# A change to a kernel

A Trainium2 kernel in raw Bass. Each change is traced through the code before it is run; then its result is given, and at the end why.

## The inputs

From the reference program:

~~~python
kernel_name = 'mk_adj_preln_d1_adj_r2_35d757'
~~~

The reference program's inputs, by name, type and shape:

~~~text
x: float32 [64, 128, 512]
adj: float32 [64, 128, 128]
L0_gnn_n2e_q_w: float32 [512, 512]
L0_gnn_n2e_q_b: float32 [512]
L0_gnn_n2e_k_w: float32 [512, 512]
L0_gnn_n2e_k_b: float32 [512]
L0_gnn_n2e_v_w: float32 [512, 512]
L0_gnn_n2e_v_b: float32 [512]
L0_gnn_e2n_q_w: float32 [512, 512]
L0_gnn_e2n_q_b: float32 [512]
L0_gnn_e2n_k_w: float32 [512, 512]
L0_gnn_e2n_k_b: float32 [512]
L0_gnn_e2n_v_w: float32 [512, 512]
L0_gnn_e2n_v_b: float32 [512]
L0_gnn_norm1_g: float32 [512]
L0_gnn_norm1_b: float32 [512]
L0_gnn_norm2_g: float32 [512]
L0_gnn_norm2_b: float32 [512]
L0_gnn_norm3_g: float32 [512]
L0_gnn_norm3_b: float32 [512]
L0_gnn_ffn_w1: float32 [2048, 512]
L0_gnn_ffn_b1: float32 [2048]
L0_gnn_ffn_w2: float32 [512, 2048]
L0_gnn_ffn_b2: float32 [512]
~~~

## The kernel

This version passes the check below. Parts that the changes do not touch are left out, as marked.

~~~python
from contextlib import ExitStack
import concourse.bass as bass
from concourse import mybir
F32 = mybir.dt.float32
F32R = mybir.dt.float32r
BF16 = mybir.dt.bfloat16
ALU = mybir.AluOpType
ACT = mybir.ActivationFunctionType
AX = mybir.AxisListType
P = 128
D = 512
KT = D // P
H = 8
HD = D // H
HU = H // 2
HV = HD + 1
GB = 4
# ... lines 18 to 21 left out
SCALE = HD ** -0.5
MASKED = -1e30
# ... lines 24 to 78 stand in the diff
            out.append(("load_h", 0, 1))
            if not last:
                out.extend([("load_x", 0), ("load_x", 1)])
# ... lines 82 to 91 left out
        if not last and u == 15:
            out.append(("keep_stats",))
        if layer == 0 and v in (4, 6):
# ... lines 95 to 129 stand in the diff
    eng.wait_ge(sem, value)
def wait_alone(eng, sem, value):
    if isinstance(value, int) and value <= 0:
        return
    eng.wait_ge(sem, value)
    eng.nop(nofuse=True)
def attention_pass(nc, x, adj, w, cols, rows_in, n2):
    ngroups = x.shape[0] // GB
    W_ORDER = ["q", "k", "v", "q2", "ek", "ev"]
    COL = {"q": 0, "k": 1, "q2": 2, "ek": 3, "g1": 4, "b1": 5}
    x_v = x.rearrange("(g b) p d -> g b p d", b=GB)
    n2_v = n2.rearrange("(g b) p d -> g b p d", b=GB)
    adj_v = adj.rearrange("(g b) i j -> g i b j", b=GB)
    def graph(view, g, b):
        if isinstance(g, int):
            return view[g, b]
        return view[bass.ds(g, 1), b].rearrange("o p d -> (o p) d")
    ctx = ExitStack()
    with ctx:
        def sb(name, shape, dt=F32):
            return ctx.enter_context(nc.sbuf_tensor(name, shape, dt))
        def sem(name):
            return ctx.enter_context(nc.semaphore(name))
        w_hi = {k: sb(f"w_{k}_hi", [P, KT, D], F32R) for k in W_ORDER}
        w_lo = {k: sb(f"w_{k}_lo", [P, KT, D], F32R) for k in W_ORDER}
        hT_hi, hT_lo = sb("hT_hi", [P, KT, R], F32R), sb("hT_lo", [P, KT, R], F32R)
        eT_hi, eT_lo = sb("eT_hi", [P, KT, R], F32R), sb("eT_lo", [P, KT, R], F32R)
        proj = {k: sb(f"proj_{k}", [P, KT, R]) for k in ("q", "k", "q2", "ek")}
# ... lines 158 to 166 stand in the diff
        mask = sb("mask", [P, GB, P], BF16)
        ident = sb("ident", [P, P])
        ident_b = sb("ident_b", [P, P], BF16)
# ... lines 170 to 179 stand in the diff
        ps_probT, ps_turn = bank[6], bank[7]
        s_const = sem("s_const")
# ... lines 182 to 186 left out
        s_fold = sem("s_fold")
        s_whi, s_wlo = sem("s_whi"), sem("s_wlo")
        s_adj = sem("s_adj")
        s_mask = sem("s_mask")
        s_xin = [sem(f"s_xin{i}") for i in range(2)]
        s_hin = [sem(f"s_hin{i}") for i in range(2)]
        s_hagain = sem("s_hagain")
        s_scores, s_peak, s_shift, s_exp = sem("s_scores"), sem("s_peak"), sem("s_shift"), sem("s_exp")
        s_pt, s_pt_evac = sem("s_pt"), sem("s_pt_evac")
        s_av, s_recip, s_norm, s_add = sem("s_av"), sem("s_recip"), sem("s_norm"), sem("s_add")
        s_tile = sem("s_tile")
        s_evac = [sem(f"s_evac{i}") for i in range(2)]
        s_turn, s_turn_hi, s_turn_lo = sem("s_turn"), sem("s_turn_hi"), sem("s_turn_lo")
# ... lines 200 to 208 stand in the diff
        def parity_heads(ap, par):
            return ap.rearrange("p (j two d) -> p two j d", two=2, d=HD)[:, par]
# ... lines 211 to 217 left out
        def _(sp):
            def load_x(g, b):
                sp.dma_start(x_row[b % 2][:, :], graph(x_v, g, b)).then_inc(s_xin[b % 2], 16)
            def load_h(g, b):
                sp.dma_start(h_row[b % 2][:, :], graph(x_v, g, b)).then_inc(s_hin[b % 2], 16)
            def load_adj(g):
# ... lines 224 to 253 stand in the diff
                        unit = 8 * layer + 2 * b - 3
                        wait_alone(sp, s_add, g * UNITS + unit + 1 if not (first and unit < 0) else 0)
                        load_h(g + 1 if layer == 2 else g, b)
                    elif step[0] == "load_adj":
# ... lines 258 to 271 stand in the diff
            nc.gpsimd.memset(ident_b[:, :], 0.0).then_inc(s_ident0, 1)
            nc.gpsimd.memset(neg_half[:, :], -0.5).then_inc(s_ident0, 1)
# ... lines 274 to 280 left out
            def norm_factors(n, mv, var, rstd, shift, s_mv, s_var, s_rstd, s_ln):
                wait_alone(pool, s_mv, n + 1)
                nc.gpsimd.tensor_scalar(var[:, :], mv[:, 1:2], LN_EPS, None, ALU.add).then_inc(s_var, 1)
                pool.wait_ge(s_var, n + 1)
                nc.gpsimd.tensor_tensor(rstd, var[:, :], neg_half[:, :], ALU.pow).then_inc(s_rstd, 1)
                wait_alone(pool, s_rstd, n + 1)
                nc.gpsimd.tensor_scalar(shift, mv[:, 0:1], rstd, -1.0, ALU.mult, ALU.mult).then_inc(s_ln, 1)
            def ln_x(n, b):
                norm_factors(n, mv_x[:, b % 2, :], var_x, ln_next[:, b, 0:1], ln_next[:, b, 1:2],
                             s_mv_x, s_var_x, s_rstd_x, s_ln_x)
# ... lines 291 to 301 stand in the diff
                        b = step[2]
                        gg = g + step[1]
                        wait_alone(pool, s_scores, (gg - 1) * UNITS + 8 + 2 * b + 2)
# ... lines 305 to 311 left out
                    elif step[0] == "add_h":
                        u = step[1]
                        b, par = (u % 8) // 2, u % 2
# ... lines 315 to 333 stand in the diff
                wait(act, s_turn, no + 1)
                nc.scalar.activation(dst[:, :, b * P:(b + 1) * P], ps_turn[:, :].rearrange("p (k r) -> p k r", k=KT),
                                     ACT.Copy).then_inc(s_turn_hi, 1)
            def split_hi(i):
                if i < 4:
                    act.wait_ge(s_stage[i % 2], 16 * (i // 2 + 1))
                else:
                    act.wait_ge(s_fold, i - 3)
                nc.scalar.activation(w_hi[W_ORDER[i]][:, :, :], (proj["q2"], proj["ek"])[i % 2][:, :, :],
                                     ACT.Copy).then_inc(s_whi, 1)
            def evac(no, t):
                kind, m = TILE_KIND[t]
                if kind in ("v", "ev"):
                    return
                wait(act, s_tile, no + 1)
                nc.scalar.activation(proj[kind][:, m, :], ps_tile[t % 2][:, :], ACT.Identity,
                                     bias=col[:, COL[kind], m:m + 1]).then_inc(s_evac[t % 2], 1)
            def keep():
# ... lines 352 to 375 stand in the diff
                        pt_evac(g * UNITS + step[1], step[1] % UNITS)
                    elif step[0] == "h_again":
                        layer, b = step[1:]
                        act.wait_ge(s_hin[b % 2], g * 64 + 16 * (2 * layer + b // 2 + 1))
                        act.wait_ge(s_keep, g + 1)
                        nc.scalar.activation(h_row[b % 2][:, :], h_row[b % 2][:, :], ACT.Relu, bias=ln_cur[:, b, 1:2],
                                             scale=ln_cur[:, b, 0:1]).then_inc(s_hagain, 1)
                    elif step[0] == "exp":
                        u = step[1]
                        act.wait_ge(s_shift, g * UNITS + u + 1)
                        nc.scalar.activation(prob[u % 2][:, :], prob[u % 2][:, :], ACT.Exp, scale=SCALE).then_inc(s_exp, 1)
                    elif step[0] == "evac":
                        evac(g * TILES + (PRO_TILES + step[1]), step[1])
                    elif step[0] == "apply":
                        apply(g * 8 + 4 * step[1] + step[2], step[2])
# ... lines 391 to 400 stand in the diff
        def _(dve):
# ... lines 402 to 418 stand in the diff
                nc.vector.tensor_tensor(lo[:, :, b * P:(b + 1) * P], ps_turn[:, :].rearrange("p (k r) -> p k r", k=KT),
                                        hi[:, :, b * P:(b + 1) * P].bitcast(F32), ALU.subtract).then_inc(s_turn_lo, 1)
            def split_lo(i):
# ... lines 422 to 430 left out
                        nc.vector.tensor_tensor(bias_row["ev"][:, :], ps_av[1][:, :], bias_row["ev"][:, :],
                                                ALU.add).then_inc(s_bias, 1)
# ... lines 433 to 437 left out
                nc.vector.tensor_tensor(w_lo[k][:, :, :], stage[:, :, :], w_hi[k][:, :, :].bitcast(F32),
                                        ALU.subtract).then_inc(s_wlo, 1)
            def evac(no, t):
                kind, b = TILE_KIND[t]
                if kind not in ("v", "ev"):
                    return
                wait(dve, s_tile, no + 1)
# ... lines 445 to 483 stand in the diff
                        n = g * UNITS + u
                        src = ps_scores[u % 2][:, :].rearrange("p (j k) -> p j k", j=HU)
                        dve.wait_ge(s_scores, n + 1)
                        nc.vector.tensor_reduce(peak[:, u % 2, :], src, AX.X, ALU.max).then_inc(s_peak, 1)
# ... lines 488 to 497 left out
                    elif step[0] == "ln_row":
                        layer, b = step[1:]
                        ln_rows(g * 8 + 4 * layer + b, b, g * UNITS + 8 * layer + 2 * b + 1)
# ... lines 501 to 507 stand in the diff
        @block.tensor
        def _(pe):
            def turn(no, src, ready, count):
                wait(pe, ready, count)
                wait(pe, s_turn_lo, no)
                for k in range(KT):
                    last = nc.tensor.transpose(ps_turn[:, k * P:(k + 1) * P], src[:, k * P:(k + 1) * P], ident[:, :])
                last.then_inc(s_turn, 1)
            def half_tile(g, t, part):
                kind, m = TILE_KIND[t]
                hi, lo = (eT_hi, eT_lo) if kind in ("ek", "ev") else (hT_hi, hT_lo)
                if part == 0:
                    wait(pe, s_evac[t % 2], g * (TILES // 2) + (PRO_TILES // 2 + t // 2))
                for k in range(2 * part, 2 * part + 2):
                    for a, c in (("hi", "hi"), ("hi", "lo"), ("lo", "hi")):
# ... lines 523 to 528 left out
                        last = nc.tensor.matmul(ps_tile[t % 2][:, :], lhsT, rhs, start=(k == 0 and a + c == "hihi"),
                                                stop=(k == KT - 1 and a == "lo"))
                if part == 1:
# ... lines 532 to 554 stand in the diff
            def transpose_probs(n, u):
                pe.wait_ge(s_exp, n + 1)
                wait(pe, s_pt_evac, n)
# ... lines 558 to 560 left out
            def attend(g, n, u):
                layer, b, par = (u % UNITS) // 8, (u % 8) // 2, u % 2
                pe.wait_ge(s_pt_evac, n + 1)
                wait(pe, s_norm, n - 1)
                if layer == 0 and u % UNITS < 2:
                    wait_tile(pe, g - 1, TILE_OF[("v", 2)])
                    wait_tile(pe, g - 1, TILE_OF[("v", 3)])
# ... lines 568 to 574 stand in the diff
                for step in steps_of_group(first, last):
                    if step[0] == "scores":
                        u = step[1]
                        layer, b, par = u // 8, (u % 8) // 2, u % 2
# ... lines 579 to 596 left out
                        half = slice(HD * par, HD * (par + 1))
# ... lines 598 to 605 left out
                    elif step[0] == "half":
                        t, part = step[1:]
# ... lines 608 to 621 stand in the diff
def ffn_steps(g_first, g_last, prep):
    out = []
    for t in range(FT):
# ... lines 625 to 627 left out
        if t or not g_first:
            out.append(("down", t - 1))
# ... lines 630 to 643 stand in the diff
            at = (8, 10, 12, 14) if not g_first else (15, 15, 15, 15)
            out.extend([("turn", b) for b in range(GB) if at[b] == t])
    return out
def ffn_pass(nc, n2, x, w1, w2, cols, rows_in, out):
    cols_n, cols_b = cols
    ngroups = x.shape[0] // GB
    x_v = x.rearrange("(g b) p d -> g b p d", b=GB)
    n2_v = n2.rearrange("(g b) p d -> g b p d", b=GB)
# ... lines 652 to 654 left out
    def graph(view, g, b):
        if isinstance(g, int):
            return view[g, b]
        return view[bass.ds(g, 1), b].rearrange("o p d -> (o p) d")
    ctx = ExitStack()
    with ctx:
        def sb(name, shape, dt=F32):
            return ctx.enter_context(nc.sbuf_tensor(name, shape, dt))
        def sem(name):
            return ctx.enter_context(nc.semaphore(name))
        w1_hi, w1_lo = sb("w1_hi", [P, KT, DF], F32R), sb("w1_lo", [P, KT, DF], F32R)
        w2_hi, w2_lo = sb("w2_hi", [P, FT, D], F32R), sb("w2_lo", [P, FT, D], F32R)
# ... lines 667 to 673 stand in the diff
        gain2, shift2 = sb("gain2", [P, D]), sb("shift2", [P, D])
        gain3, shift3 = sb("gain3", [P, D]), sb("shift3", [P, D])
        bias_down = act_f[1]
        col = sb("fcol", [P, 2, KT])
# ... lines 678 to 680 left out
        st = sb("fst", [P, 2, 6])
        mv = sb("fmv", [P, 2, 2])
        var = sb("fvar", [P, 1])
        ln = sb("fln", [P, 2, 2])
        bank = [ctx.enter_context(nc.psum_tensor(f"fbank{i}", [P, 512], F32)) for i in range(8)]
        ps_up, ps_down, ps_turn, ps_vec = bank[0:2], bank[2:6], bank[6], bank[7]
        s_const = sem("f_const")
        s_ident0, s_ident = sem("f_ident0"), sem("f_ident")
        s_shift2 = sem("f_shift2")
        s_w1in = [sem(f"f_w1in{i}") for i in range(2)]
        s_w2in = [sem(f"f_w2in{i}") for i in range(2)]
# ... lines 692 to 698 stand in the diff
        s_down = sem("f_down")
        s_sum = sem("f_sum")
        s_bn, s_mv, s_var, s_rstd, s_ln = (sem(f"f_{n}") for n in ("bn", "mv", "var", "rstd", "ln"))
        s_apply, s_gain3, s_xb, s_out = sem("f_apply"), sem("f_gain3"), sem("f_xb"), sem("f_out")
        s_store = [sem(f"f_store{b}") for b in range(GB)]
# ... lines 704 to 715 left out
        def _(sp):
# ... lines 717 to 723 stand in the diff
                sp.dma_start(stage1[t % 2], w1_v[t]).then_inc(s_w1in[t % 2], 16)
                sp.dma_start(stage2[t % 2], w2_v[t]).then_inc(s_w2in[t % 2], 16)
            def store(g, par, b):
                wait_alone(sp, s_out, g * GB + (b + 1))
                sp.dma_start(graph(out_v, g, b), n_row[par][:, b, :]).then_inc(s_store[b], 16)
# ... lines 729 to 737 left out
            def body(g, par, first, last):
                for step in ffn_steps(first, last, first):
                    if step[0] == "prep":
                        load_weights(step[1])
                    elif step[0] == "load_n2":
                        b = step[1]
                        if first:
                            sp.wait_ge(s_wlo, 2 * FT)
                        else:
# ... lines 747 to 762 stand in the diff
        def _(pool):
# ... lines 764 to 768 left out
            pool.wait_ge(s_const, 16 * 7)
# ... lines 770 to 776 left out
            def finish(g, par, b):
                n = g * GB + b
                wait_alone(pool, s_mv, n + 1)
                nc.gpsimd.tensor_scalar(var[:, :], mv[:, b % 2, 1:2], LN_EPS, None, ALU.add).then_inc(s_var, 1)
                pool.wait_ge(s_var, n + 1)
                if not (isinstance(g, int) and n < 2):
                    pool.wait_ge(s_apply, n - 1)
                nc.gpsimd.tensor_tensor(ln[:, b % 2, 0:1], var[:, :], neg_half[:, :], ALU.pow).then_inc(s_rstd, 1)
# ... lines 785 to 797 stand in the diff
                for step in ffn_steps(first, last, first):
                    if step[0] == "turn":
# ... lines 800 to 808 stand in the diff
                act.wait_ge(s_turn, n + 1)
                nc.scalar.activation(nT_hi[par][:, :, b * P:(b + 1) * P], ps_turn[:, :].rearrange("p (k r) -> p k r", k=KT),
                                     ACT.Copy).then_inc(s_turn_hi, 1)
            def prep_hi(t):
                act.wait_ge(s_fold, t + 1)
                nc.scalar.activation(w1_hi[:, :, t * P:(t + 1) * P], stage1[t % 2], ACT.Copy).then_inc(s_whi, 1)
                act.wait_ge(s_w2in[t % 2], 16 * (t // 2 + 1))
                nc.scalar.activation(w2_hi[:, t, :], stage2[t % 2], ACT.Copy).then_inc(s_whi, 1)
            def apply(n, par, b):
                act.wait_ge(s_ln, n + 1)
                nc.scalar.activation(n_row[par][:, b, :], n_row[par][:, b, :], ACT.Identity, bias=ln[:, b % 2, 1:2],
                                     scale=ln[:, b % 2, 0:1]).then_inc(s_apply, 1)
# ... lines 821 to 849 left out
        def _(dve):
            def turn_lo(n, par, b):
                dve.wait_ge(s_turn_hi, n + 1)
                nc.vector.tensor_tensor(nT_lo[par][:, :, b * P:(b + 1) * P], ps_turn[:, :].rearrange("p (k r) -> p k r", k=KT),
                                        nT_hi[par][:, :, b * P:(b + 1) * P].bitcast(F32), ALU.subtract).then_inc(s_turn_lo, 1)
# ... lines 855 to 865 left out
            def stats(g, n, par, b):
                if not (isinstance(n, int) and n < 2):
                    dve.wait_ge(s_ln, n - 1)
                dve.wait_ge(s_sum, n + 1)
                nc.vector.bn_stats(st[:, b % 2, :], n_row[par][:, b, :]).then_inc(s_bn, 1)
                wait_alone(dve, s_bn, n + 1)
                nc.vector.bn_aggr(mv[:, b % 2, :], st[:, b % 2, :]).then_inc(s_mv, 1)
            def add_residual(g, par, b):
                n = g * GB + b
# ... lines 875 to 880 stand in the diff
                if b < 2:
                    prep(b)
            def body(g, par, first, last):
                for step in ffn_steps(first, last, first):
# ... lines 885 to 896 left out
                    elif step[0] == "add_res":
# ... lines 898 to 910 stand in the diff
                pe.wait_ge(s_n2in[b], g * 16 + 16)
                wait(pe, s_turn_lo, n)
                for k in range(KT):
                    last = nc.tensor.transpose(ps_turn[:, k * P:(k + 1) * P], n_row[par][:, b, k * P:(k + 1) * P], ident[:, :])
                last.then_inc(s_turn, 1)
# ... lines 916 to 967 left out
def kernel(**inputs):
# ... lines 969 to 985 left out
    rows = ("n2e_v_b", "e2n_v_b", "norm2_g", "norm2_b", "ffn_b2", "norm3_g", "norm3_b")
# ... lines 987 to 992 left out
    n2 = nc.dram_tensor("n2_scratch", shape, _mybir.dt.float32, kind="Internal").ap()
# ... lines 994 to 1000 left out
~~~

## The check

Each version is built for the chip and then run in the instruction-level simulator with its race detector on. The run must end, and the outputs must be finite and agree with the reference within bounds. A version can fail by a data race, a semaphore race, a deadlock, NaN or inf, wrong values, a read of memory that it has not written, or a refusal by the build. The simulator fills memory that was never written with NaN and refuses most reads of bytes that still belong to an earlier tile. The race detector takes semaphore waits and drains, with what follows from them, as order. Queue order serves between TensorE's matmuls and transposes, except in the row-tile case below; on another engine it does not order a compute instruction's write after an earlier compute instruction's read, whatever the distance. It also counts as data races, when nothing orders them, two engines on one PSUM bank and 32-partition quadrant, reads included; two matmuls from different row tiles of one tiling mode into one bank and quadrant; and two Pool instructions in which different Q7 cores both read or both write the same 16 partitions, the cores being counted from each operand's start partition. A wait on an engine's compute instruction covers its earlier compute instructions. Most reads of SBUF or PSUM bytes last written under another tensor's name are refused, padding included.

## Change 1, to the kernel above

~~~diff
--- before.py
+++ after.py
@@ -24,55 +24,59 @@
 UNITS = 4 * GB
 TILES = 24
 PRO_TILES = 12
-TILE_KIND = ([("q2", m) for m in range(KT)] + [("ev", 0), ("ev", 1), ("ev", 2)]
+TILE_KIND = ([("q2", 0), ("q2", 1), ("q2", 2), ("ev", 0), ("q2", 3), ("ev", 1), ("ev", 2)]
              + [("ek", m) for m in range(KT)] + [("ev", 3)]
              + [(w, m) for m in range(KT) for w in ("q", "k")] + [("v", b) for b in range(GB)])
 TILE_OF = {k: t for t, k in enumerate(TILE_KIND)}
+HALVES_L0 = (1,) * 8
+HALVES_L1 = (3,) * 8
 TRANSPOSES = 8
 def steps_of_group(first, last):
-    halves = [("half", t, s) for t in range(TILES) for s in range(2)]
     out = []
-    def tile(kind, idx, parts=(0, 1)):
-        for s in parts:
-            out.append(("half", TILE_OF[(kind, idx)], s))
-            if s == 1:
-                out.append(("evac", TILE_OF[(kind, idx)]))
+    def halves(lo, hi):
+        for n in range(lo, hi):
+            out.append(("half", n // 2, n % 2))
+            if n % 2 == 1:
+                out.append(("evac", n // 2))
+    def tile(kind, idx):
+        t = TILE_OF[(kind, idx)]
+        halves(2 * t, 2 * t + 2)
     def finish(u):
         out.extend([("pt", u), ("pt_evac", u)])
     def values(u):
         out.extend([("av", u), ("norm", u), ("add_h", u)])
     for u in range(UNITS):
         layer, v = divmod(u, 8)
-        b = v // 2
         out.extend([("scores", u), ("shift", u)])
         prev = u - 1 if u else -1
         has_prev = u not in (0, 8) or (u == 0 and not first)
+        if v % 2 == 0:
+            b = v // 2 - 2
+            if b >= 0:
+                out.append(("apply", layer, b))
+            elif layer == 0 and not first:
+                out.append(("apply", -1, b + 4))
         if has_prev:
             finish(prev)
+        out.append(("exp", u))
         if v % 2 == 0:
-            out.append(("h_again", layer, b))
-        out.append(("exp", u))
+            out.append(("h_again", layer, v // 2))
+        if not last and u in (5, 7):
+            out.append(("relu_x", (u - 5) // 2))
+        if v in (3, 5, 7):
+            out.append(("ln_row", layer, (v - 3) // 2))
+        if u == 1 and not first:
+            out.append(("ln_row", -1, 3))
         if u == 0 and not first:
             out.append(("mask", 0, 3))
-        if u == 1:
-            if not first:
-                out.extend([("ln_row", -1, 3), ("apply", -1, 3)])
-            if not last:
-                out.append(("load_adj",))
-        if v in (3, 5, 7):
-            out.extend([("ln_row", layer, (v - 3) // 2), ("apply", layer, (v - 3) // 2)])
+        if u == 1 and not last:
+            out.append(("load_adj",))
         if not last and u in (4, 6):
-            out.extend([("ln_x", (u - 4) // 2), ("relu_x", (u - 4) // 2)])
+            out.append(("ln_x", (u - 4) // 2))
         if layer == 0:
-            for h in halves[u:u + 1]:
-                out.append(h)
-                if h[2] == 1:
-                    out.append(("evac", h[1]))
+            halves(sum(HALVES_L0[:v]), sum(HALVES_L0[:v + 1]))
         elif not last:
-            for h in halves[24 + 3 * v:27 + 3 * v]:
-                out.append(h)
-                if h[2] == 1:
-                    out.append(("evac", h[1]))
+            halves(24 + sum(HALVES_L1[:v]), 24 + sum(HALVES_L1[:v + 1]))
         if has_prev:
             values(prev)
         if u == 0:
@@ -95,35 +99,33 @@
             out.extend([("t_edge", v // 2 - 2), ("t_evac", "edge", v // 2 - 2)])
         if u == 7:
             finish(7)
-            tile("ev", 0, (0,))
+            out.append(("apply", 0, 2))
+            halves(8, 9)
             values(7)
+            halves(9, 10)
             out.append(("load_h", 1, 1))
-            out.append(("ln_row", 0, 3))
-            tile("ev", 0, (1,))
-            out.extend([("t_edge", 2), ("t_evac", "edge", 2)])
+            out.extend([("t_edge", 2), ("t_evac", "edge", 2), ("ln_row", 0, 3)])
             tile("ev", 1)
-            out.append(("apply", 0, 3))
             if not last:
                 out.extend([("t_h", 0), ("t_evac", "h", 0), ("load_x", 2)])
-            tile("ev", 2, (0,))
+            out.append(("apply", 0, 3))
+            halves(12, 13)
             out.extend([("t_edge", 3), ("t_evac", "edge", 3)])
-            tile("ev", 2, (1,))
+            halves(13, 14)
             tile("ek", 0)
             if not last:
                 out.extend([("t_h", 1), ("t_evac", "h", 1), ("load_x", 3), ("ln_x", 2), ("relu_x", 2)])
             tile("ek", 1)
+            if not last:
+                out.extend([("ln_x", 3), ("relu_x", 3)])
             tile("ek", 2)
             if not last:
-                out.extend([("t_h", 2), ("t_evac", "h", 2), ("ln_x", 3), ("relu_x", 3)])
+                out.extend([("t_h", 2), ("t_evac", "h", 2)])
             tile("ek", 3)
             if not last:
                 out.extend([("t_h", 3), ("t_evac", "h", 3)])
             tile("ev", 3)
     return out
-def transpose_index(kind, b, last):
-    if last:
-        return b
-    return {"edge": (0, 1, 2, 4), "h": (3, 5, 6, 7)}[kind][b]
 def wait(eng, sem, value):
     if isinstance(value, int) and value <= 0:
         return
@@ -158,9 +160,9 @@
         val = {k: sb(f"val_{k}", [P, GB, H, HV]) for k in ("v", "ev")}
         h_row = [sb(f"h_row{i}", [P, D]) for i in range(2)]
         x_row = [sb(f"x_row{i}", [P, D]) for i in range(2)]
-        row = [sb(f"row{i}", [P, D]) for i in range(2)]
+        row = [sb(f"row{i}", [P, D]) for i in range(GB)]
         prob = [sb(f"prob{i}", [P, HU * P]) for i in range(2)]
-        probT = [sb(f"probT{i}", [P, HU * P]) for i in range(2)]
+        probT = sb("probT", [P, HU * P])
         bias_row = {"v": sb("bias_v", [P, D]), "ev": sb("bias_ev", [P, D])}
         col = sb("col", [P, 6, KT])
         adj_in = sb("adj_in", [P, GB, P])
@@ -170,10 +172,10 @@
         neg_half = sb("neg_half", [P, 1])
         peak = sb("peak", [P, 2, HU])
         recip = sb("recip", [P, 2, HU])
-        st_row, st_x = sb("st_row", [P, 6]), sb("st_x", [P, 6])
-        mv_row, mv_x = sb("mv_row", [P, 2, 2]), sb("mv_x", [P, 2, 2])
+        st_row, st_x = sb("st_row", [P, GB, 6]), sb("st_x", [P, 2, 6])
+        mv_row, mv_x = sb("mv_row", [P, GB, 2]), sb("mv_x", [P, 2, 2])
         var_row, var_x = sb("var_row", [P, 1]), sb("var_x", [P, 1])
-        ln_row = sb("ln_row", [P, 2, 2])
+        ln_row = sb("ln_row", [P, GB, 2])
         ln_next, ln_cur = sb("ln_next", [P, GB, 2]), sb("ln_cur", [P, GB, 2])
         bank = [ctx.enter_context(nc.psum_tensor(f"bank{i}", [P, 512], F32)) for i in range(8)]
         ps_scores, ps_tile, ps_av = bank[0:2], bank[2:4], bank[4:6]
@@ -200,9 +202,12 @@
         s_bn_row, s_mv_row, s_var_row, s_rstd_row, s_ln_row = (sem(f"s_{n}_row") for n in ("bn", "mv", "var", "rstd", "ln"))
         s_bn_x, s_mv_x, s_var_x, s_rstd_x, s_ln_x = (sem(f"s_{n}_x") for n in ("bn", "mv", "var", "rstd", "ln"))
         s_apply, s_relu, s_keep = sem("s_apply"), sem("s_relu"), sem("s_keep")
-        s_store = [sem(f"s_store{i}") for i in range(2)]
-        def turn_no(g, kind, b, last):
-            return GB + TRANSPOSES * g + transpose_index(kind, b, last)
+        s_store = [sem(f"s_store{i}") for i in range(GB)]
+        def turn_no(g, kind, b):
+            order = {"edge": (0, 1, 2, 4), "h": (3, 5, 6, 7)}[kind]
+            if isinstance(g, int) and g == ngroups - 1:
+                order = range(GB)
+            return GB + TRANSPOSES * g + order[b]
         def wait_tile(eng, g, t):
             wait(eng, s_evac[t % 2], (PRO_TILES + TILES * g) // 2 + t // 2 + 1 if isinstance(g, int)
                  else g * (TILES // 2) + (PRO_TILES // 2 + t // 2 + 1))
@@ -224,30 +229,32 @@
                 src = adj_v[g] if isinstance(g, int) else adj_v[bass.ds(g, 1)].rearrange("o i b j -> (o i) b j")
                 sp.dma_start(adj_in[:, :, :], src).then_inc(s_adj, 16)
             def store_n2(g, b):
-                sp.dma_start(graph(n2_v, g, b), row[b % 2][:, :]).then_inc(s_store[b % 2], 16)
+                wait_alone(sp, s_store[(b - 1) % GB], (g + (1 if b else 0)) * 16)
+                sp.dma_start(graph(n2_v, g, b), row[b][:, :]).then_inc(s_store[b], 16)
             load_x(0, 0)
             load_x(0, 1)
-            sp.dma_start(col[:, :, :], cols).then_inc(s_const, 16)
-            for k, src in zip(("v", "ev"), rows_in):
-                sp.dma_start(bias_row[k][:, :], src.partition_broadcast(P)).then_inc(s_const, 16)
-            load_adj(0)
+            for b in (2, 3):
+                sp.dma_start(h_row[b % 2][:, :], graph(x_v, 0, b)).then_inc(s_xin[b % 2], 16)
             stage = (proj["q2"], proj["ek"])
             for i, k in enumerate(W_ORDER):
                 if i >= 2:
                     sp.wait_ge(s_wlo, i - 1)
                 sp.dma_start(stage[i % 2][:, :, :], w[k].rearrange("(k p) n -> p k n", p=P)).then_inc(s_stage[i % 2], 16)
-                if i < 2:
-                    sp.wait_ge(s_turn, i + 1)
-                    load_x(0, i + 2)
+                if i == 1:
+                    sp.dma_start(col[:, :, :], cols).then_inc(s_const, 16)
+                    for kk, src in zip(("v", "ev"), rows_in):
+                        sp.dma_start(bias_row[kk][:, :], src.partition_broadcast(P)).then_inc(s_const, 16)
+                    load_adj(0)
+            sp.wait_ge(s_turn, 4)
             load_h(0, 0)
             def body(g, first, last):
                 for step in steps_of_group(first, last):
                     if step[0] == "load_x":
                         b = step[1]
                         if b < 2:
-                            wait_alone(sp, s_turn, 4 if first else turn_no(g - 1, "h", b + 2, False) + 1)
+                            wait_alone(sp, s_turn, 4 if first else turn_no(g - 1, "h", b + 2) + 1)
                         else:
-                            wait_alone(sp, s_turn, turn_no(g, "h", b - 2, False) + 1)
+                            wait_alone(sp, s_turn, turn_no(g, "h", b - 2) + 1)
                         load_x(g + 1, b)
                     elif step[0] == "load_h":
                         layer, b = step[1:]
@@ -258,14 +265,15 @@
                         wait_alone(sp, s_mask, g * GB + GB)
                         load_adj(g + 1)
                     elif step[0] == "apply" and step[1] != 0:
-                        gg, b = (g, step[2]) if step[1] == 1 else (g - 1, 3)
+                        gg, b = (g if step[1] == 1 else g - 1), step[2]
                         wait_alone(sp, s_apply, gg * 8 + 4 + b + 1)
                         store_n2(gg, b)
             run_groups(sp, body)
-            sp.wait_ge(s_apply, 8 * ngroups)
-            store_n2(ngroups - 1, 3)
-            for i in range(2):
-                sp.wait_ge(s_store[i], 16 * 2 * ngroups)
+            for b in (2, 3):
+                sp.wait_ge(s_apply, 8 * (ngroups - 1) + 4 + b + 1)
+                store_n2(ngroups - 1, b)
+            for b in range(GB):
+                sp.wait_ge(s_store[b], 16 * ngroups)
         @block.gpsimd
         def _(pool):
             nc.gpsimd.memset(ident[:, :], 0.0).then_inc(s_ident0, 1)
@@ -291,11 +299,12 @@
             def ln_rows(n, b):
                 if not (isinstance(n, int) and n < 2):
                     wait_alone(pool, s_apply, n - 1)
-                norm_factors(n, mv_row[:, b % 2, :], var_row, ln_row[:, b % 2, 0:1], ln_row[:, b % 2, 1:2],
+                norm_factors(n, mv_row[:, b, :], var_row, ln_row[:, b, 0:1], ln_row[:, b, 1:2],
                              s_mv_row, s_var_row, s_rstd_row, s_ln_row)
             for b in range(GB):
+                ln_x(b, b)
+            for b in range(GB):
                 make_mask(0, b)
-                ln_x(b, b)
             def body(g, first, last):
                 for step in steps_of_group(first, last):
                     if step[0] == "mask":
@@ -315,19 +324,19 @@
                         n = g * UNITS + u
                         pool.wait_ge(s_norm, n + 1)
                         pool.wait_ge(s_hagain, g * 8 + u // 2 + 1)
-                        out = parity_heads(row[b % 2][:, :], par)
+                        out = parity_heads(row[b][:, :], par)
                         nc.gpsimd.tensor_tensor(out, out, parity_heads(h_row[b % 2][:, :], par), ALU.add).then_inc(s_add, 1)
             run_groups(pool, body)
             n = ngroups * UNITS - 1
             pool.wait_ge(s_norm, n + 1)
-            out = parity_heads(row[1][:, :], 1)
+            out = parity_heads(row[3][:, :], 1)
             nc.gpsimd.tensor_tensor(out, out, parity_heads(h_row[1][:, :], 1), ALU.add).then_inc(s_add, 1)
             ln_rows(ngroups * 8 - 1, 3)
         @block.scalar
         def _(act):
-            def relu_x(n, b):
+            def relu_x(n, b, rows=x_row):
                 act.wait_ge(s_ln_x, n + 1)
-                nc.scalar.activation(x_row[b % 2][:, :], x_row[b % 2][:, :], ACT.Relu, bias=ln_next[:, b, 1:2],
+                nc.scalar.activation(rows[b % 2][:, :], rows[b % 2][:, :], ACT.Relu, bias=ln_next[:, b, 1:2],
                                      scale=ln_next[:, b, 0:1]).then_inc(s_relu, 1)
             def turn_hi(no, kind, b):
                 dst = hT_hi if kind == "h" else eT_hi
@@ -352,24 +361,26 @@
                 nc.scalar.activation(ln_cur[:, :, :], ln_next[:, :, :], ACT.Copy).then_inc(s_keep, 1)
             def apply(n, b):
                 act.wait_ge(s_ln_row, n + 1)
-                nc.scalar.activation(row[b % 2][:, :], row[b % 2][:, :], ACT.Identity, bias=ln_row[:, b % 2, 1:2],
-                                     scale=ln_row[:, b % 2, 0:1]).then_inc(s_apply, 1)
+                nc.scalar.activation(row[b][:, :], row[b][:, :], ACT.Identity, bias=ln_row[:, b, 1:2],
+                                     scale=ln_row[:, b, 0:1]).then_inc(s_apply, 1)
+            for b in range(GB):
+                relu_x(b, b, x_row if b < 2 else h_row)
+                if b:
+                    turn_hi(b - 1, "h", b - 1)
+            turn_hi(GB - 1, "h", GB - 1)
+            split_hi(0)
+            split_hi(1)
+            keep()
             act.wait_ge(s_const, 48)
-            for b in range(GB):
-                relu_x(b, b)
-                turn_hi(b, "h", b)
-                if b < 2:
-                    split_hi(b)
-            keep()
-            split_hi(2)
-            split_hi(3)
             for t in range(TILES - PRO_TILES, TILES):
                 evac(t - PRO_TILES, t)
+                if t - (TILES - PRO_TILES) in (1, 3):
+                    split_hi((t - (TILES - PRO_TILES)) // 2 + 2)
             split_hi(4)
             split_hi(5)
             def pt_evac(n, u):
                 act.wait_ge(s_pt, n + 1)
-                nc.scalar.activation(probT[u % 2][:, :], ps_probT[:, :], ACT.Copy).then_inc(s_pt_evac, 1)
+                nc.scalar.activation(probT[:, :], ps_probT[:, :], ACT.Copy).then_inc(s_pt_evac, 1)
             def body(g, first, last):
                 for step in steps_of_group(first, last):
                     if step[0] == "pt_evac":
@@ -391,10 +402,11 @@
                     elif step[0] == "relu_x":
                         relu_x(g * GB + (GB + step[1]), step[1])
                     elif step[0] == "t_evac":
-                        turn_hi(turn_no(g, step[1], step[2], last), step[1], step[2])
+                        turn_hi(turn_no(g, step[1], step[2]), step[1], step[2])
                     elif step[0] == "keep_stats":
                         keep()
             run_groups(act, body)
+            apply(ngroups * 8 - 2, 2)
             pt_evac(ngroups * UNITS - 1, UNITS - 1)
             apply(ngroups * 8 - 1, 3)
         @block.vector
@@ -402,17 +414,17 @@
             for k in ("v", "ev"):
                 last_ones = nc.vector.memset(val[k][:, :, :, HD:HV], 1.0).then_inc(s_ones, 1)
             def stats(n, src, st, mv, s_bn, s_mv):
-                nc.vector.bn_stats(st[:, :], src).then_inc(s_bn, 1)
+                nc.vector.bn_stats(st, src).then_inc(s_bn, 1)
                 wait_alone(dve, s_bn, n + 1)
-                nc.vector.bn_aggr(mv, st[:, :]).then_inc(s_mv, 1)
-            def ln_x(g, n, b):
+                nc.vector.bn_aggr(mv, st).then_inc(s_mv, 1)
+            def ln_x(g, n, b, rows=x_row):
                 dve.wait_ge(s_xin[b % 2], g * 32 + 16 * (b // 2 + 1))
                 if not (isinstance(n, int) and n < 2):
                     dve.wait_ge(s_ln_x, n - 1)
-                stats(n, x_row[b % 2][:, :], st_x, mv_x[:, b % 2, :], s_bn_x, s_mv_x)
+                stats(n, rows[b % 2][:, :], st_x[:, b % 2, :], mv_x[:, b % 2, :], s_bn_x, s_mv_x)
             def ln_rows(n, b, unit_no):
                 dve.wait_ge(s_add, unit_no + 1)
-                stats(n, row[b % 2][:, :], st_row, mv_row[:, b % 2, :], s_bn_row, s_mv_row)
+                stats(n, row[b][:, :], st_row[:, b, :], mv_row[:, b, :], s_bn_row, s_mv_row)
             def turn_lo(no, kind, b):
                 hi, lo = (hT_hi, hT_lo) if kind == "h" else (eT_hi, eT_lo)
                 dve.wait_ge(s_turn_hi, no + 1)
@@ -445,39 +457,32 @@
                 nc.vector.tensor_tensor(val[kind][:, b, :, 0:HD], ps_tile[t % 2][:, :].rearrange("p (h d) -> p h d", h=H),
                                         bias_row[kind][:, :].rearrange("p (h d) -> p h d", h=H),
                                         ALU.add).then_inc(s_evac[t % 2], 1)
+            for b in range(GB):
+                ln_x(0, b, b, x_row if b < 2 else h_row)
+            for b in range(GB):
+                turn_lo(b, "h", b)
+            for i in range(4):
+                split_lo(i)
             dve.wait_ge(s_const, 48)
-            for b in range(GB):
-                ln_x(0, b, b)
-                turn_lo(b, "h", b)
-                if b < 2:
-                    split_lo(b)
-            split_lo(2)
-            split_lo(3)
-            for t in range(TILES - PRO_TILES, TILES):
-                evac(t - PRO_TILES, t)
             split_lo(4)
-            split_lo(5)
+            for b in range(GB):
+                evac(8 + b, TILE_OF[("v", b)])
+                if b == 1:
+                    split_lo(5)
             dve.wait_ge(s_bias, 2)
             def normalise(g, n, u):
                 layer, b, par = (u % UNITS) // 8, (u % 8) // 2, u % 2
                 dve.wait_ge(s_av, n + 1)
                 src = ps_av[par][:, 0:HU * HV].rearrange("p (j d) -> p j d", d=HV)
                 nc.vector.reciprocal(recip[:, par, :], src[:, :, HD]).then_inc(s_recip, 1)
-                if par == 0:
-                    if layer == 0 and b >= 2:
-                        dve.wait_ge(s_turn, turn_no(g, "edge", b - 2, u_last[0]) + 1)
-                    elif layer == 0:
-                        wait(dve, s_store[b % 2], g * 32)
-                    elif b < 2:
-                        dve.wait_ge(s_turn, turn_no(g, "edge", b + 2, u_last[0]) + 1)
-                    else:
-                        dve.wait_ge(s_store[b % 2], g * 32 + 16)
+                if par == 0 and layer == 0:
+                    wait(dve, s_store[b], g * 16)
+                elif par == 0:
+                    dve.wait_ge(s_turn, turn_no(g, "edge", b) + 1)
                 dve.wait_ge(s_recip, n + 1)
-                nc.vector.tensor_tensor(parity_heads(row[b % 2][:, :], par), src[:, :, 0:HD],
+                nc.vector.tensor_tensor(parity_heads(row[b][:, :], par), src[:, :, 0:HD],
                                         recip[:, par, :].unsqueeze(2).broadcast_to([P, HU, HD]), ALU.mult).then_inc(s_norm, 1)
-            u_last = [False]
             def body(g, first, last):
-                u_last[0] = last
                 for step in steps_of_group(first, last):
                     if step[0] == "shift":
                         u = step[1]
@@ -501,7 +506,7 @@
                     elif step[0] == "ln_x":
                         ln_x(g + 1, g * GB + (GB + step[1]), step[1])
                     elif step[0] == "t_evac":
-                        turn_lo(turn_no(g, step[1], step[2], last), step[1], step[2])
+                        turn_lo(turn_no(g, step[1], step[2]), step[1], step[2])
             run_groups(dve, body)
             normalise(ngroups, ngroups * UNITS - 1, -1)
             ln_rows(ngroups * 8 - 1, 3, ngroups * UNITS - 1)
@@ -532,23 +537,29 @@
                     last.then_inc(s_tile, 1)
             pe.wait_ge(s_ident, 2)
             for b in range(GB):
-                turn(b, x_row[b % 2], s_relu, b + 1)
+                turn(b, (x_row if b < 2 else h_row)[b % 2], s_relu, b + 1)
             pe.wait_ge(s_turn_lo, GB)
-            for t in range(TILES - PRO_TILES, TILES):
-                pe.wait_ge(s_wlo, {"q": 1, "k": 2, "v": 3}[TILE_KIND[t][0]])
-                half_tile(-1, t, 0)
-                half_tile(-1, t, 1)
+            def first_tiles(kinds):
+                for t in range(TILES - PRO_TILES, TILES):
+                    if TILE_KIND[t] in kinds:
+                        pe.wait_ge(s_wlo, {"q": 1, "k": 2, "v": 3}[TILE_KIND[t][0]])
+                        half_tile(-1, t, 0)
+                        half_tile(-1, t, 1)
+            first_tiles([(w_, m) for w_ in ("q", "k") for m in range(KT)])
+            pe.wait_ge(s_const, 48)
             pe.wait_ge(s_stage[0], 48)
             for m in range(KT):
                 for k in range(KT):
                     last = nc.tensor.matmul(ps_av[0][:, m:m + 1], proj["q2"][:, k, m * P:(m + 1) * P],
                                             col[:, COL["b1"], k:k + 1], start=(k == 0), stop=(k == KT - 1))
             last.then_inc(s_matvec, 1)
+            first_tiles([("v", 0), ("v", 1)])
             pe.wait_ge(s_stage[1], 48)
             for k in range(KT):
                 last = nc.tensor.matmul(ps_av[1][:, :], col[:, COL["b1"], k:k + 1].broadcast_to([P, P]),
                                         proj["ek"][:, k, :], start=(k == 0), stop=(k == KT - 1))
             last.then_inc(s_matvec, 1)
+            first_tiles([("v", 2), ("v", 3)])
             pe.wait_ge(s_wlo, 6)
             pe.wait_ge(s_bias, 2)
             pe.wait_ge(s_ones, 2)
@@ -568,7 +579,7 @@
                 elif layer == 1 and par == 0:
                     wait_tile(pe, g, TILE_OF[("ev", b)])
                 for j in range(HU):
-                    last = nc.tensor.matmul(ps_av[par][:, j * HV:(j + 1) * HV], probT[u % 2][:, j * P:(j + 1) * P],
+                    last = nc.tensor.matmul(ps_av[par][:, j * HV:(j + 1) * HV], probT[:, j * P:(j + 1) * P],
                                             val[("v", "ev")[layer]][:, b, 2 * j + par, :], start=True, stop=True)
                 last.then_inc(s_av, 1)
             def body(g, first, last):
@@ -608,14 +619,14 @@
                         if part == 0 and TILE_KIND[t][0] in ("ev", "ek", "q"):
                             kind, m = TILE_KIND[t]
                             turned = ("edge", m) if kind == "ev" else ("edge", 3) if kind == "ek" else ("h", 3)
-                            pe.wait_ge(s_turn_lo, turn_no(g, *turned, last) + 1)
+                            pe.wait_ge(s_turn_lo, turn_no(g, *turned) + 1)
                         half_tile(g, t, part)
                     elif step[0] == "t_edge":
                         b = step[1]
-                        turn(turn_no(g, "edge", b, last), row[b % 2], s_apply, g * 8 + (b + 1))
+                        turn(turn_no(g, "edge", b), row[b], s_apply, g * 8 + (b + 1))
                     elif step[0] == "t_h":
                         b = step[1]
-                        turn(turn_no(g, "h", b, last), x_row[b % 2], s_relu, g * GB + (GB + b + 1))
+                        turn(turn_no(g, "h", b), x_row[b % 2], s_relu, g * GB + (GB + b + 1))
             run_groups(pe, body)
             transpose_probs(ngroups * UNITS - 1, UNITS - 1)
             attend(ngroups - 1, ngroups * UNITS - 1, UNITS - 1)
@@ -630,14 +641,16 @@
         out.append(("split", t))
         if t == 0 and not g_first:
             out.extend([("add_res", mt) for mt in range(GB)])
-        if t in (2, 3) and not g_first:
-            out.append(("load_x", -1, t))
         if 1 <= t <= GB and not g_first:
-            out.extend([("finish", t - 1)])
+            out.append(("finish", t - 1))
+        if 2 <= t <= GB + 1 and not g_first:
+            out.append(("gain", t - 2))
         if 5 <= t < 5 + GB and not g_last and not g_first:
             out.append(("load_n2", t - 5))
-        if t in (9, 10):
-            out.append(("load_x", 0, t - 9))
+        if 7 <= t < 7 + GB:
+            out.append(("load_x", t - 7))
+        if 11 <= t < 11 + GB:
+            out.append(("shift_x", t - 11))
         if t == FT - 2 and g_first and not g_last:
             out.extend([("load_n2", b) for b in range(GB)])
         if not g_last:
@@ -667,7 +680,7 @@
         nT_hi = [sb(f"nT_hi{i}", [P, KT, R], F32R) for i in range(2)]
         nT_lo = [sb(f"nT_lo{i}", [P, KT, R], F32R) for i in range(2)]
         n_row = [sb(f"n_row{i}", [P, GB, D]) for i in range(2)]
-        x_res = [sb(f"x_res{i}", [P, D]) for i in range(2)]
+        x_res = [sb(f"x_res{i}", [P, D]) for i in range(GB)]
         act_f = [sb(f"act_f{i}", [P, R]) for i in range(2)]
         act_hi = [sb(f"act_hi{i}", [P, R], F32R) for i in range(2)]
         act_lo = [sb(f"act_lo{i}", [P, R], F32R) for i in range(2)]
@@ -692,7 +705,7 @@
         s_matvec, s_bias, s_fold = sem("f_matvec"), sem("f_bias"), sem("f_fold")
         s_whi, s_wlo = sem("f_whi"), sem("f_wlo")
         s_n2in = [sem(f"f_n2in{b}") for b in range(GB)]
-        s_xin = [sem(f"f_xin{i}") for i in range(2)]
+        s_xin = [sem(f"f_xin{i}") for i in range(GB)]
         s_turn, s_turn_hi, s_turn_lo = sem("f_turn"), sem("f_turn_hi"), sem("f_turn_lo")
         s_gain, s_res = sem("f_gain"), sem("f_res")
         s_up, s_gelu, s_act_hi, s_act = sem("f_up"), sem("f_gelu"), sem("f_act_hi"), sem("f_act")
@@ -717,7 +730,7 @@
             def load_n2(g, par, b):
                 sp.dma_start(n_row[par][:, b, :], graph(n2_v, g, b)).then_inc(s_n2in[b], 16)
             def load_x(g, b):
-                sp.dma_start(x_res[b % 2][:, :], graph(x_v, g, b)).then_inc(s_xin[b % 2], 16)
+                sp.dma_start(x_res[b][:, :], graph(x_v, g, b)).then_inc(s_xin[b], 16)
             def load_weights(t):
                 if t >= 2:
                     sp.wait_ge(s_wlo, 2 * (t - 1))
@@ -747,16 +760,13 @@
                             wait_alone(sp, s_store[b], g * 16)
                         load_n2(g + 1, 1 - par, b)
                     elif step[0] == "load_x":
-                        gg, b = g + step[1], step[2]
-                        wait_alone(sp, s_out, gg * GB + (b - 1))
-                        load_x(gg, b)
-                    elif step[0] == "finish":
+                        wait_alone(sp, s_out, g * GB + (step[1] + 1 - GB))
+                        load_x(g, step[1])
+                    elif step[0] == "gain":
                         store(g - 1, 1 - par, step[1])
             run_pairs(sp, body)
             for b in range(GB):
                 store(ngroups - 1, 1, b)
-                if b < 2:
-                    load_x(ngroups - 1, b + 2)
             for b in range(GB):
                 sp.wait_ge(s_store[b], 16 * ngroups)
         @block.gpsimd
@@ -785,13 +795,14 @@
                 wait_alone(pool, s_rstd, n + 1)
                 nc.gpsimd.tensor_scalar(ln[:, b % 2, 1:2], mv[:, b % 2, 0:1], ln[:, b % 2, 0:1], -1.0,
                                         ALU.mult, ALU.mult).then_inc(s_ln, 1)
-                pool.wait_ge(s_xin[b % 2], g * 32 + 16 * (b // 2 + 1))
-                nc.gpsimd.tensor_tensor(x_res[b % 2][:, :], x_res[b % 2][:, :], shift3[:, :], ALU.add).then_inc(s_xb, 1)
-                pool.wait_ge(s_apply, n + 1)
-                nc.gpsimd.tensor_tensor(n_row[par][:, b, :], n_row[par][:, b, :], gain3[:, :], ALU.mult).then_inc(s_gain3, 1)
+            def shift_x(g, b):
+                pool.wait_ge(s_xin[b], g * 16 + 16)
+                nc.gpsimd.tensor_tensor(x_res[b][:, :], x_res[b][:, :], shift3[:, :], ALU.add).then_inc(s_xb, 1)
+            def add_x(g, par, b):
+                n = g * GB + b
                 pool.wait_ge(s_gain3, n + 1)
                 pool.wait_ge(s_xb, n + 1)
-                nc.gpsimd.tensor_tensor(n_row[par][:, b, :], n_row[par][:, b, :], x_res[b % 2][:, :], ALU.add).then_inc(s_out, 1)
+                nc.gpsimd.tensor_tensor(n_row[par][:, b, :], n_row[par][:, b, :], x_res[b][:, :], ALU.add).then_inc(s_out, 1)
             for b in range(GB):
                 residual(b, 0, b)
             def body(g, par, first, last):
@@ -800,9 +811,16 @@
                         residual(g * GB + (GB + step[1]), 1 - par, step[1])
                     elif step[0] == "finish":
                         finish(g - 1, 1 - par, step[1])
+                    elif step[0] == "gain":
+                        add_x(g - 1, 1 - par, step[1])
+                    elif step[0] == "shift_x":
+                        shift_x(g, step[1])
             run_pairs(pool, body)
             for b in range(GB):
                 finish(ngroups - 1, 1, b)
+                if b:
+                    add_x(ngroups - 1, 1, b - 1)
+            add_x(ngroups - 1, 1, GB - 1)
         @block.scalar
         def _(act):
             def turn_hi(n, par, b):
@@ -875,6 +893,9 @@
                 dve.wait_ge(s_down, g * (FT * GB) + ((FT - 1) * GB + b + 1))
                 dve.wait_ge(s_res, n + 1)
                 nc.vector.tensor_tensor(n_row[par][:, b, :], ps_down[b][:, :], n_row[par][:, b, :], ALU.add).then_inc(s_sum, 1)
+            def gain(n, par, b):
+                dve.wait_ge(s_apply, n + 1)
+                nc.vector.tensor_tensor(n_row[par][:, b, :], n_row[par][:, b, :], gain3[:, :], ALU.mult).then_inc(s_gain3, 1)
             dve.wait_ge(s_const, 16 * 7)
             for b in range(GB):
                 turn_lo(b, 0, b)
@@ -898,13 +919,17 @@
                         add_residual(g - 1, 1 - par, step[1])
                     elif step[0] == "finish":
                         stats(g - 1, g * GB + (step[1] - GB), 1 - par, step[1])
+                    elif step[0] == "gain":
+                        gain(g * GB + (step[1] - GB), 1 - par, step[1])
                     elif step[0] == "turn":
                         turn_lo(g * GB + (GB + step[1]), 1 - par, step[1])
             run_pairs(dve, body)
             for b in range(GB):
                 add_residual(ngroups - 1, 1, b)
-            for b in range(GB):
                 stats(ngroups - 1, (ngroups - 1) * GB + b, 1, b)
+                if b:
+                    gain((ngroups - 1) * GB + b - 1, 1, b - 1)
+            gain(ngroups * GB - 1, 1, GB - 1)
         @block.tensor
         def _(pe):
             def turn(n, g, par, b):
~~~

### Trace

1. The diff in order.
   - Step list: `TILE_KIND` reordered, `HALVES_L0`/`HALVES_L1` added, applies delayed, relu split from ln_x; `transpose_index` folded into `turn_no`.
   - Buffers: `row` 2→4, `probT` 2→1, `st_*`, `mv_row`, `ln_row` widened, `s_store` 2→4.
   - SP: the prologue loads x graphs 2 and 3 into `h_row` on `s_xin`; constants load later; n2 stores are chained.
   - Pool, ACT, DVE, PE prologues reordered, with `row[b]` indexing and `first_tiles`.
   - FFN: `x_res` and `s_xin` per b; new steps gain and shift_x, Pool running `add_x` at gain; the gain multiply moves to DVE.

2. Space in attention, bytes per partition (R = GB*P = 512). Weights 12 x 8192, hT/eT 32768 and proj 32768 give 163840. `val` adds 16640; h_row, x_row and row add 16384; prob and probT 6144; bias 4096. col 96, adj_in 2048, mask 1024, identities 768 and small tiles about 364 give about 211404, against about 208 KiB. It fits by about 1.5 KiB. FFN: 128 + 32 + 16 + 8 + 12 + 8 KiB = 204 KiB plus under 1 KiB of small tiles. `stage1`/`stage2` are defined in lines not printed.

3. Single `probT`: can ACT overwrite it while `attend(n-1)` reads? `pt_evac(n)` waits `s_pt >= n+1`. The transposes of n follow `attend(n-1)` on PE, because `values(prev)` comes before the next `finish`. The Trainium skill's PSUM page has matmuls completing in program order, so the wait covers the read.

4. Tile schedule. Layer 0 emits halves 0..7 (tiles 0..3), u=7 emits 8 to 23, and layer 1 emits 24..47 in threes. Tile 3 = ev0 runs at u=6,7, after `t_edge 0` at u=4, and PE waits on `s_turn_lo` for edge 0. ev1 (t=5) needs edge 1 from u=6; ev2 follows `t_edge 2`; ek follows `t_edge 3`. The transpose order edge 0,1,2, h0, edge 3, h1,2,3 matches (0,1,2,4) and (3,5,6,7). In the last group `order = range(GB)`. Does ev0 overwrite `val["ev"][:,0]` too soon? The previous group's unit 15 attends at u=0 on PE, before tile 3, and the DVE evac waits `s_tile`.

5. Four rows. Layer 0 `normalise` waits `s_store[b] >= 16g`; layer 1 waits `s_turn` for edge b. For b=3, the store of g-1 issues at u=2 of group g, and the row is rewritten from u=7. `ln_row -1,3` at u=1 needs add_h(15), emitted at u=0, and its apply is at u=2. The chain `wait_alone(sp, s_store[(b-1)%GB], ...)` for b=0 asks 16g of slot 3, issued earlier; for b=1 it asks 16(g+1) of slot 0, also issued. No cycle. The tail applies b=2 then b=3, and SP stores both.

6. Prologue progress. DVE `ln_x` 2 waits `s_ln_x >= 1`; Pool runs all four `ln_x` before the masks. ACT `split_hi(2)` follows evac of q0 and k0, which need `s_wlo` 1 and 2. `split_lo(4)` needs `split_hi(4)`, reached once ACT has evacuated eight tiles. PE v0 (t=20) waits for evac of t=18, an ACT one. v0 and v1 come before the second matvec, and DVE evacuates both before `split_lo(5)`. v2 waits for v0's evac. The interior of split_lo is not printed; no cycle shows.

7. `h_row` as a staging place: is it reloaded too early? `sp.wait_ge(s_turn, 4)` precedes `load_h(0, 0)`, and `load_h(0,1)` comes later on SP. PE's transposes of graphs 2 and 3 are then finished. Closed.

8. The semaphore of those staging loads. SP issues, with no wait between:
   - `load_x(0, 0)`: x_row[0], `s_xin[0]` += 16
   - `load_x(0, 1)`: x_row[1], `s_xin[1]` += 16
   - b=2: `sp.dma_start(h_row[b % 2]...).then_inc(s_xin[b % 2], 16)`: h_row[0], `s_xin[0]` += 16
   - b=3: h_row[1], `s_xin[1]` += 16

   DVE `ln_x(0, 0, ...)` does `dve.wait_ge(s_xin[b % 2], g * 32 + 16 * (b // 2 + 1))`, that is `s_xin[0] >= 16`, then reads x_row[0] in bn_stats. Can only the first DMA supply those 16? The old code placed `sp.wait_ge(s_turn, i + 1)` before `load_x(0, i + 2)`, so graph 2 was issued only after graph 0 had been transposed, after this wait. That wait is gone. The DMA page of the Trainium skill says completion is not FIFO per issuing engine, and that with two DMAs in flight on one semaphore the later one's engine completions can fill the earlier one's count. The threshold 16 can be met by h_row[0]'s increment, or by a mixture. `s_xin[1]` has the same fault for b=1. For b=2 and b=3 the threshold is 32, both loads, and is sound.

9. Does anything else order x_row[0]'s load before bn_stats? DVE earlier runs only `val` memsets; Pool and ACT follow DVE through `s_mv_x` and `s_ln_x`. SP's first later wait is `s_wlo >= 1`, well after. Nothing closes step 8.

10. Steady-state `s_xin`: `load_x` b=0 waits on the earlier h turn 2, b=2 on h turn 0, so each wait value is consumed before the next increment issues. `s_const` is awaited only at its full 48 in the printed attention lines.

11. FFN. `load_x` b at t=7+b waits `s_out >= 4g+b-3`, the count after add_x(g-1,b), which frees `x_res[b]`. `shift_x` waits `s_xin[b] >= 16g+16`, with one load in flight per semaphore. DVE `gain` waits `s_apply >= n+1`; `add_x` waits `s_gain3` and `s_xb`; the store waits `s_out`. Two SBUF operands on DVE start at partition 0. The tail interleaves stats n with gain n-1, and Pool runs finish n, then add_x n-1: no cycle.

12. Weighing. Schedule, space, row reuse and FFN hand-offs hold on the printed lines. The remaining fault is at the kernel's first loads: two unordered DMAs increment `s_xin[0]` and a wait for 16 sits between their totals. It is structural and present on every schedule. The same fault could be reported as an unordered read of x_row[0], but its root is a wait that different increments can meet. The forecast is a semaphore race; the remaining doubt is whether the detector treats same-queue DMAs as ordered.

Verdict before the run: it fails with a semaphore race (chance of passing: 17 in 100).

### Result

The version failed with a semaphore race.

~~~text
SemaphoreRace: DVE (I-1596) waits for semaphore $113 s_xin0 >= 16, which can be met by SP (I-52) (incremented it to 16) and also by SP (I-54) (incremented it to 32): on hardware the wait may pass after either.
~~~

## Trying a fix

Step 8 found this fault: DVE (I-1596) is the `ln_x` wait on `s_xin0` for 16, met by SP (I-52), `load_x(0, 0)`, or SP (I-54), the `h_row` staging load. Holding each staging load until its semaphore reads 16 keeps later counts intact. `keep_stats` has a separate unguarded reuse, mended too.

~~~diff
--- before.py
+++ after.py
@@ -235,4 +235,5 @@
             load_x(0, 1)
             for b in (2, 3):
+                sp.wait_ge(s_xin[b % 2], 16)
                 sp.dma_start(h_row[b % 2][:, :], graph(x_v, 0, b)).then_inc(s_xin[b % 2], 16)
             stage = (proj["q2"], proj["ek"])
@@ -405,4 +406,5 @@
                         turn_hi(turn_no(g, step[1], step[2]), step[1], step[2])
                     elif step[0] == "keep_stats":
+                        act.wait_ge(s_hagain, g * 8 + 8)
                         keep()
             run_groups(act, body)
~~~

Each staging increment now follows the 16 that `ln_x` counts, and thresholds stay unchanged. Since `h_again` moved behind `exp`, `pt_evac(14)` no longer covers the read of `ln_cur` at unit 14 that `keep` overwrites; the wait for the group's eighth `s_hagain` does. Neither wait needs later work, so no cycle is added, and no space is used. The remaining risk is a fault in left-out lines that the first message hid. Chance of passing: 77 in 100.

The patched version passed the check.

The run confirms that the race on `s_xin` is gone; the patched version was not run on a chip. The staging waits cure the fault but give up an overlap: SP issues each `h_row` load only after the `x_row` load on the same semaphore has landed, and the weight loads only after both have. Separate semaphores for the staging loads, with adjusted counts, would keep it. The `s_hagain` wait before `keep()` was never tested alone, so it is not proven needed. The argument for it also assumes that the left-out lines, such as 82 to 91 of the step list, bring no other wait that covers the read.

## Why change 1 failed

The deciding rule is in the message and in the Trainium skill's DMA page: two DMAs in flight on one semaphore can fill each other's count. Among DMAs that raise one semaphore, an increment that a wait does not count is safe only when it is ordered after that wait or after the increments that it counted. Before the change, `sp.wait_ge(s_turn, i + 1)` ahead of `load_x(0, i + 2)` gave the first kind of order. A chip would be harmed too, since `bn_stats` could read rows that have not landed.

The trace in hindsight. The forecast was right, and step 8 decided it. The result settles step 12's doubt whether "the detector treats same-queue DMAs as ordered" for this wait: it does not take these two DMAs' increments of `s_xin0` as ordered.

The recounted numbers hold, among them 211404 bytes in step 2 and 4g+b-3 in step 11. Step 6 rested on the left-out interior of `split_lo`, and step 11 on left-out FFN lines.

One move was passed over in the trace: `("exp", u)` now precedes `h_again`, so the `s_exp` wait for unit 14 no longer covers the `h_again` that reads `ln_cur` before `keep` overwrites it. A second race there is likely, but no run showed it, because the patched version mends it together with the first fault. Step 12's claim that the schedule holds is therefore likely false on this point.

To carry over. When a prologue change lets DMAs be issued earlier, go through the waits on each completion semaphore, and check that every increment that a wait does not count is ordered after that wait or after the increments that it counts.
